# A change to a kernel

A Trainium2 kernel in raw Bass. Each change is traced through the code before it is run; then its result is given, and at the end why.

## The inputs

From the reference program:

~~~python
kernel_name = 'mk_adaln_attn_ffn_d1_seqx_r4_6756a5'
~~~

The reference program's inputs, by name, type and shape:

~~~text
x: float32 [64, 64, 512]
itok_B_0_7: int32 [64]
fside_8xS_0: float32 [8, 64]
itok_B_1_198: int32 [64]
L0_cond_weights: float32 [8, 64, 64]
L0_attn_Wq: float32 [512, 512]
L0_attn_Wk: float32 [512, 512]
L0_attn_Wv: float32 [512, 512]
L0_attn_Wo: float32 [512, 512]
L0_cond2_weights: float32 [200, 64, 64]
L0_ffn_w_up: float32 [1024, 512]
L0_ffn_w_down: float32 [512, 1024]
~~~

## The kernel

This version passes the check below. Parts that the changes do not touch are left out, as marked.

~~~python
from contextlib import ExitStack
import concourse.bass as bass
from concourse import mybir
ALU = mybir.AluOpType
ACT = mybir.ActivationFunctionType
AX = mybir.AxisListType
F32 = mybir.dt.float32
F32R = mybir.dt.float32r
BF16 = mybir.dt.bfloat16
I32 = mybir.dt.int32
RADD = bass.bass_isa.ReduceOp.add
P = 128
B, T, D = 64, 64, 512
H, DH = 16, 32
FF = 1024
NPAIR = B // 2
KC = D // P
FC = FF // P
HC = P // DH
GT = 2 * P
AHEAD = 4
MAGIC = 12582912.0
QB = 127.0
# ... lines 24 to 26 left out
def adaln_attn_ffn(nc, x, idx1, bias_table, idx2, w1, wqT, wkT, wvT, woT, w2, upT, downT, cst, out):
    ctx = ExitStack()
    with ctx:
        def sb(name, shape, dt=F32):
            return ctx.enter_context(nc.sbuf_tensor(name, shape, dt))
        def sem(name):
            return ctx.enter_context(nc.semaphore(name))
        names = ["wk", "wq", "wv", "wo"]
        w_hi = {n: sb(f"{n}_hi", [P, KC, D], F32R) for n in names}
        w_lo = {n: sb(f"{n}_lo", [P, KC, D], F32R) for n in names}
        up_w = sb("up_w", [P, KC, FF], BF16)
        down_w = sb("down_w", [P, FC, D], BF16)
        cst_sb = sb("cst_sb", [P, N_CST])
        alibi = cst_sb[:, 0:H * T].rearrange("p (h k) -> p h k", h=H)
        had = cst_sb[:, H * T:H * T + P]
# ... lines 42 to 48 stand in the diff
        x_in = sb("x_in", [P, 2, D])
        w1_in = sb("w1_in", [P, 2, T])
        bias_in = sb("bias_in", [P, 2, P])
        x_res = sb("x_res", [P, 2, D])
        w2_in = sb("w2_in", [P, 2, T])
        h_sum = sb("h_sum", [P, 2, KC, P])
        h_hi = sb("h_hi", [P, 2, KC, GT], F32R)
        h_lo = sb("h_lo", [P, 2, KC, GT], F32R)
        kT = sb("kT", [P, 2, KC, GT])
        qT = sb("qT", [P, 2, KC, GT])
        v_kd = sb("v_kd", [P, 4, 2, KC // 2, P])
        k_bd = sb("k_bd", [P, 2, KC, 2, P])
        s = sb("s", [P, 2, H, T])
        srow = sb("srow", [P, 3, H])
        pT = sb("pT", [P, 2, KC, P])
        oT_hi = sb("oT_hi", [P, KC, P], F32R)
        oT_lo = sb("oT_lo", [P, KC, P], F32R)
# ... lines 66 to 73 stand in the diff
        sq_hi = sb("sq_hi", [P, FC, P], F32R)
        sq_lo = sb("sq_lo", [P, FC, P], F32R)
        hid = sb("hid", [P, 2, FC, P])
        hid_odd = sb("hid_odd", [P, FC // 2, P])
# ... lines 78 to 83 stand in the diff
        wsum = sb("wsum", [P, 2, 6])
# ... lines 85 to 90 stand in the diff
        s_cst = sem("s_cst")
        p_alibi = sem("p_alibi")
# ... lines 93 to 99 stand in the diff
        s_wlo = sem("s_wlo")
        s_fraw = [sem(f"s_fraw{i}") for i in range(2)]
        a_fsum = sem("a_fsum")
# ... lines 103 to 114 left out
        s_s = sem("s_s")
        s_pt = sem("s_pt")
        s_pv = sem("s_pv")
# ... lines 118 to 124 stand in the diff
        s_scale = sem("s_scale")
        s_down = sem("s_down")
        a_hhi = sem("a_hhi")
        a_qk = sem("a_qk")
        a_v = sem("a_v")
        a_exp = sem("a_exp")
        a_pt = sem("a_pt")
# ... lines 132 to 138 stand in the diff
        a_odd = sem("a_odd")
        d_h = sem("d_h")
        d_hadr = sem("d_hadr")
        d_alibi = sem("d_alibi")
        d_max = sem("d_max")
# ... lines 144 to 155 stand in the diff
        d_fly = sem("d_fly")
        d_colmax = sem("d_colmax")
        d_max2 = sem("d_max2")
# ... lines 159 to 165 left out
        d_g = sem("d_g")
        d_out = sem("d_out")
        d_hlo1 = sem("d_hlo1")
# ... lines 169 to 175 stand in the diff
        def pair(p):
            return 0 <= p < NPAIR
        def jobs_done(c, n):
            return N_JOBS + min(4 * c + n + 1, LAST_JOB)
        def next_group(c):
            return 4 * c < LAST_JOB
        def ring(c, n):
            return bank[2 + (7 * c + n) % 2]
        def cond_out(ps):
            return ps[:, :].rearrange("p (e n) -> p e n", e=2)[:, :, 0:KC * T].rearrange("p e (m t) -> p e m t", m=KC)
        def h_out(c):
            return cond_out((ps67, ps45)[c % 2] if c < AHEAD else ps01)
        pv_out = ps67[:, :].rearrange("p (b n) -> p b n", b=2)[:, :, 0:2 * P].rearrange("p b (a t) -> p b a t", a=KC // 2)
# ... lines 189 to 194 left out
        def ffn_half(n, half):
            return (up_w, down_w)[n][:].rearrange("p a b -> p (a b)")[:, half * HALF:(half + 1) * HALF]
        def butterflies(eng, src, dst, st, done):
# ... lines 198 to 200 left out
            for n, op in enumerate((ALU.add, ALU.subtract)):
# ... lines 202 to 204 left out
        STAGES = {"wk": [(k_bd, 0, KC)], "wq": [(s, 0, KC)], "wv": [(v_kd, 0, KC)], "wo": [(x1, 0, 2), (gT, 2, 3), (gT2, 3, 4)]}
        def part(w, k0, k1):
            return w[:, k0:k1, :].rearrange("p a b -> p (a b)")
        JOBS = [("wk", m) for m in range(KC)] + [("wq", m) for m in range(KC)]
# ... lines 209 to 213 left out
        def load_w1_bias(eng, sl, index):
            for e, b in enumerate(index):
                r = slice(e * T, e * T + T)
                eng.dma_start(w1_in[r, sl, :], w1[bass.ds(b, 1)].rearrange("a c d -> (a c) d")).then_inc(s_cin1[sl], 16)
                eng.dma_start(bias_in[:, sl, r], bias_table[bass.ds(b, 1), :].broadcast_to([P, T])).then_inc(s_cin1[sl], 16)
# ... lines 219 to 224 left out
        def _(sp):
# ... lines 226 to 255 left out
            for c in range(N_STEP):
                if pair(c + 6):
                    load_cond1(c + 6, c + 5)
                if pair(c - 3):
                    sp.wait_ge(d_out, c - 2)
# ... lines 261 to 264 left out
            sp.wait_ge(s_stored[0], 16 * (NPAIR // 2))
            sp.wait_ge(s_stored[1], 16 * (NPAIR // 2))
        @block.tensor
        def _(pe):
            def condition(dst, tokens, w):
                for m in range(KC):
                    for e in range(2):
                        r = slice(e * T, e * T + T)
                        for f in range(2):
                            n = m * P + f * T
                            mm = pe.matmul(dst[f * T:f * T + T, e, m, :], tokens[r, n:n + T], w[r, :], start=True, stop=True)
                return mm
            def cond1(c):
                condition(h_out(c), x_in[:, c % 2, :], w1_in[:, c % 2, :]).then_inc(s_h, 1)
            def split_product(dst, lhs, rhs):
                parts = [(0, 0), (0, 1), (1, 0)]
                for k in range(KC):
                    for n, (a, b) in enumerate(parts):
                        mm = pe.matmul(dst, lhs(a, k), rhs(b, k), start=(k == 0 and n == 0),
                                       stop=(k == KC - 1 and n == 2))
                return mm
# ... lines 286 to 290 left out
            def keep_clock(n, bf, dst=bank[0]):
                for _ in range(n):
                    pe.matmul(dst, bf[:, 0:P], bf[:, 0:512], start=True, stop=True)
            def scores(c):
                pe.wait_ge(a_qk, N_JOBS + 8 * (c // 2))
                pe.wait_ge(a_kbd, c + 1)
                for m in range(KC):
                    for r in range(2):
                        rows = slice(r * T, r * T + T)
                        for e in range(2):
                            t0 = (c % 2) * P + e * T
                            dst = bank[r][e * T:e * T + T, :].rearrange("q (a h b k) -> q a b h k", a=2, h=2, b=2)
                            mm = pe.matmul(dst[:, m // 2, m % 2], qT[rows, (c // 2) % 2, m, t0:t0 + T],
                                           k_bd[rows, c % 2, m, :, e * T:e * T + T], start=True, stop=True)
                        if m == KC - 1:
                            mm.then_inc(s_s, 1)
            def qk(c, n):
                job = 4 * c + n
                if job % N_JOBS == 0:
                    pe.wait_ge(p_hlo, c + 4)
                if n == 0 and c >= 3:
# ... lines 312 to 329 stand in the diff
                              lambda b, k: w[b][:, k, :]).then_inc(s_v, 1)
            def w_total(n):
                pe.wait_ge(s_cst, 16)
                pe.wait_ge(s_fsum, 3 * n + 1)
                pe.matmul(ps_total, wsum[:, n, 5:6].broadcast_to([P, P]), had[:, 0:1], start=True, stop=True).then_inc(s_ftotal, 1)
            def turn_p(c, r):
                if r == 0 and pair(c + AHEAD):
                    pe.wait_ge(d_h, c + AHEAD + 1)
                pe.wait_ge(p_pn, 2 * c + r + 1)
                for m in range(KC):
                    j = 8 * r + 2 * m
                    mm = pe.transpose(bank[r][:, m * P:(m + 1) * P],
                                      s[:, c % 2, j:j + 2, :].rearrange("p h k -> p (h k)"), ident)
# ... lines 343 to 349 stand in the diff
                        n = a * P + e * T
                        for j in range(HC):
                            d = slice(j * DH, j * DH + DH)
                            for b in range(2):
                                rows = slice(b * T, b * T + T)
                                mm = pe.matmul(bank[6 + b][d, n:n + T], v_kd[rows, c % 4, e, a, d],
                                               pT[rows, j // 2, 2 * a + j % 2, e * T:e * T + T], start=True, stop=True)
                mm.then_inc(s_pv, 1)
            def o_product(c):
                if c == 0:
                    pe.wait_ge(s_wlo, 4)
                pe.wait_ge(d_olo, c + 1)
# ... lines 362 to 368 stand in the diff
            def cond2(c):
# ... lines 370 to 389 stand in the diff
                if f == 0:
                    pe.wait_ge(s_fready, 2)
                for m in range(4 * half, 4 * half + 4):
                    for k in range(KC):
                        mm = pe.matmul(ps45[:, m * P:(m + 1) * P], up_w[:, k, m * P:(m + 1) * P], q1T[:, k, :],
                                       start=(k == 0), stop=(k == KC - 1))
                mm.then_inc(s_up, 1)
            def hadamard2(f, half):
                if f == 0:
                    pe.wait_ge(d_hadr, 1)
                pe.wait_ge(d_sqlo, 2 * f + half + 1)
                for part in (sq_hi, sq_lo):
                    mm = pe.matmul(bank[4 + half], had_r[:, :], part[:, 4 * half:4 * half + 4, :].rearrange("p a b -> p (a b)"),
                                   start=part is sq_hi, stop=part is sq_lo)
                mm.then_inc(s_f2, 1)
            def turn_max(f):
                pe.wait_ge(d_colmax, f + 1)
                pe.transpose(ps_max, hid_max[:, :], ident).then_inc(s_maxt, 1)
            def spread_scale(f):
                pe.wait_ge(d_scale2, f + 1)
                pe.matmul(ps_scale, sc2[:, f % 2, 4:5].broadcast_to([P, P]), ident, start=True, stop=True).then_inc(s_scale, 1)
            def down(f):
                if f == 0:
                    pe.wait_ge(s_fready, 4)
# ... lines 414 to 421 stand in the diff
                    pe.wait_ge(d_out, f - 1)
                for k in range(FC):
# ... lines 424 to 430 stand in the diff
            def next_cond1(c):
                pe.wait_ge(s_cin1[c % 2], (c // 2 + 3) * 80)
                pe.wait_ge(d_h, c + AHEAD)
                pe.wait_ge(d_alibi, 2 * c + 2)
                cond1(c + AHEAD)
            def first_job():
                for n, (w, h) in enumerate(((w_hi, h_hi), (w_lo, h_hi), (w_hi, h_lo))):
# ... lines 438 to 440 left out
                    for k in range(KC):
                        mm = pe.matmul(bank[2][:, 0:GT], w["wk"][:, k, 0:P], h[:, 0, k, :], start=(n == 0 and k == 0),
                                       stop=(n == 2 and k == KC - 1))
# ... lines 444 to 450 stand in the diff
            for job in range(1, 8):
                if job % KC == 0:
                    pe.wait_ge(s_wlo, job // KC + 1)
                if job >= 2:
                    pe.wait_ge(a_qk, job - 1)
                qk_job(0, job, bank[2 + job % 2])
                if job >= 6:
                    first_cond1(job - 4)
            for c in range(N_STEP):
# ... lines 460 to 467 left out
                if c == NPAIR + 2:
                    keep_clock(10, up_w[:, 0, :])
                if pair(c - 3):
                    down(c - 3)
                if c == NPAIR + 1:
                    keep_clock(6, up_w[:, 0, :])
                if c == 1:
                    qk(1, 0)
                if pair(c - 1):
                    o_product(c - 1)
# ... lines 478 to 521 stand in the diff
                rows = src.rearrange("(k p) n -> p k n", p=P)
                for t, k0, k1 in STAGES[name]:
                    act.dma_start(flat(t).rearrange("p (k n) -> p k n", k=k1 - k0), rows[:, k0:k1, :]).then_inc(s_wraw[name], 16)
            def split_w(name):
                act.wait_ge(s_wraw[name], 16 * len(STAGES[name]))
                for t, k0, k1 in STAGES[name]:
                    ins = act.activation(part(w_hi[name], k0, k1), flat(t), ACT.Copy)
                ins.then_inc(a_whi, 1)
            def copy_hi(c):
                act.wait_ge(d_h, c + 1)
                act.activation(h_hi[:, (c // 2) % 2, :, (c % 2) * P:(c % 2) * P + P], h_sum[:, c % 2],
                               ACT.Copy).then_inc(a_hhi, 1)
            def copy_qk(count, group, job, src):
                act.wait_ge(s_qk, count)
                name, m = JOBS[job]
                act.activation((kT if name == "wk" else qT)[:, group % 2, m, :], src[:, 0:GT], ACT.Copy).then_inc(a_qk, 1)
            def copy_next_qk(c, n):
                job = 4 * c + n
                copy_qk(N_JOBS + job + 1, 1 + job // N_JOBS, job % N_JOBS, ring(c, (QK0, QK1, QK2, QK3)[n]))
            def copy_v(c):
                act.wait_ge(s_v, c + 1)
                blocks = ring(c, VAL).rearrange("t (a b n) -> t a b n", b=2, n=P)
                for e in range(2):
                    for b in range(2):
                        ins = act.activation(v_kd[b * T:b * T + T, c % 4, e], blocks[e * T:e * T + T, :, b, :], ACT.Copy)
                ins.then_inc(a_v, 1)
            def spread_k(c):
                act.wait_ge(a_qk, N_JOBS * (c // 2) + KC)
                t = slice((c % 2) * P, (c % 2) * P + P)
                for h in range(2):
                    ins = act.activation(k_bd[:, c % 2, :, h, :], kT[:, (c // 2) % 2, :, t], ACT.Copy, scale=slot_mask[:, h:h + 1])
                ins.then_inc(a_kbd, 1)
            def exp(c, half):
                act.wait_ge(d_max, 2 * c + half + 1)
                for j in range(8 * half, 8 * half + 8):
                    ins = act.activation(s[:, c % 2, j, :], s[:, c % 2, j, :], ACT.Exp, bias=srow[:, 0, j:j + 1], scale=-1.0,
                                         accum_out=srow[:, 1, j:j + 1])
                ins.then_inc(a_exp, 1)
            def copy_pt(c, r):
                act.wait_ge(s_pt, 2 * c + r + 1)
                act.activation(pT[:, r].rearrange("p a b -> p (a b)"), bank[r], ACT.Copy).then_inc(a_pt, 1)
            def copy_o(c):
                act.wait_ge(s_pv, c + 1)
# ... lines 565 to 574 stand in the diff
                act.wait_ge(s_up, 2 * f + half + 1)
                act.activation(half_of(sq, half), bank[4 + half], ACT.Relu).then_inc(a_relu, 1)
            def square(f, half):
                act.wait_ge(a_relu, 2 * f + half + 1)
                act.activation(half_of(sq, half), half_of(sq, half), ACT.Square).then_inc(a_sq, 1)
            def square_hi(f, half):
                act.wait_ge(a_sq, 2 * f + half + 1)
                act.activation(half_of(sq_hi, half), half_of(sq, half), ACT.Copy).then_inc(a_sqhi, 1)
            def copy_odd(f, half):
                act.wait_ge(s_f2, 2 * f + half + 1)
                odd = ps_f2[:, 4 * half:4 * half + 4].rearrange("p (a two) t -> p a two t", two=2)[:, :, 1]
                act.activation(hid_odd[:, 2 * half:2 * half + 2, :], odd, ACT.Copy).then_inc(a_odd, 1)
# ... lines 587 to 589 left out
            def w_round(n, half):
                act.wait_ge(s_fsum, 3 * n + 3)
                st = ffn_stage(n, half)
# ... lines 593 to 599 stand in the diff
            act.wait_ge(s_cin1[1], 80)
            load_w("wq", wqT)
            load_w("wv", wvT)
# ... lines 603 to 606 left out
            copy_qk(1, 0, 0, bank[2])
# ... lines 608 to 610 left out
            for job in range(1, 4):
                copy_qk(job + 1, 0, job, bank[2 + job % 2])
            act.wait_ge(s_mask, 1)
            act.wait_ge(s_wlo, 1)
            spread_k(0)
            for job in range(4, 8):
                copy_qk(job + 1, 0, job, bank[2 + job % 2])
                if job == 6:
                    copy_hi(2)
            copy_hi(3)
# ... lines 621 to 626 stand in the diff
                    relu(c - 2, 0)
                    square(c - 2, 0)
                    relu(c - 2, 1)
# ... lines 630 to 634 left out
                if pair(c):
                    exp(c, 0)
# ... lines 637 to 671 stand in the diff
                if c == 1:
# ... lines 673 to 679 stand in the diff
                    dve.tensor_copy(part(w_hi[name], k0, k1), flat(t)).then_inc(d_whi, 1)
            def lo_part(name, hi_done, count):
                dve.wait_ge(hi_done, count)
                for t, k0, k1 in STAGES[name]:
                    ins = dve.tensor_tensor(part(w_lo[name], k0, k1), flat(t), part(w_hi[name], k0, k1).bitcast(F32), ALU.subtract)
                ins.then_inc(s_wlo, 1)
            def w_abs_sum(n, half):
                dve.wait_ge(s_fraw[half], 16 * (n + 1))
                dve.tensor_reduce(wsum[:, n, half:half + 1], ffn_stage(n, half), AX.X, ALU.add,
                                  apply_absolute_value=True).then_inc(d_fsum, 1)
            def add_bias(c):
                dve.wait_ge(s_h, c + 1)
                b = bias_in[:, c % 2, :].rearrange("p (e t) -> p e t", e=2).unsqueeze(2).broadcast_to([P, 2, KC, T])
                dve.tensor_tensor(by_batch(h_sum[:, c % 2]), h_out(c), b, ALU.add).then_inc(d_h, 1)
            def w_total(n):
                dve.wait_ge((d_fsum, a_fsum)[n], 2)
                dve.tensor_tensor(wsum[:, n, 5:6], wsum[:, n, 0:1], wsum[:, n, 1:2], ALU.add).then_inc(s_fsum, 1)
            def w_scale(n):
                dve.wait_ge(s_ftotal, n + 1)
                dve.tensor_scalar(wsum[:, n, 3:4], ps_total, 1.0 / (D * FF), EPS, ALU.mult, ALU.max).then_inc(s_fsum, 1)
                dve.wait_ge(s_fsum, 3 * n + 2)
                dve.reciprocal(wsum[:, n, 4:5], wsum[:, n, 3:4]).then_inc(s_fsum, 1)
            def clip_low(n, half):
                dve.wait_ge(a_fround, 2 * n + half + 1)
                dve.tensor_scalar(ffn_half(n, half), ffn_stage(n, half), MAGIC, -1.0, ALU.subtract, ALU.max).then_inc(s_fclip, 1)
# ... lines 705 to 709 left out
            def add_alibi(c, half):
                hs = slice(8 * half, 8 * half + 8)
                dve.wait_ge(s_s, 2 * c + half + 1)
                dve.scalar_tensor_tensor(s[:, c % 2, hs, :].rearrange("p h k -> p (h k)"), bank[half], -DH ** -0.5,
                                         alibi[:, hs, :].rearrange("p h k -> p (h k)"), ALU.mult, ALU.subtract).then_inc(d_alibi, 1)
            def row_max(c, half):
                hs = slice(8 * half, 8 * half + 8)
                dve.wait_ge(d_alibi, 2 * c + half + 1)
                dve.tensor_reduce(srow[:, 0, hs], s[:, c % 2, hs, :], AX.X, ALU.min).then_inc(d_max, 1)
            def exp_recip(c, half):
                hs = slice(8 * half, 8 * half + 8)
                dve.wait_ge(a_exp, 2 * c + half + 1)
                dve.reciprocal(srow[:, 2, hs], srow[:, 1, hs]).then_inc(d_recip, 1)
            def split_o(c):
                dve.wait_ge(a_ohi, c + 1)
                dve.tensor_tensor(by_bank(oT_lo[:]), pv_out, by_bank(oT_hi[:].bitcast(F32)), ALU.subtract).then_inc(d_olo, 1)
            def add_x(c):
                dve.wait_ge(s_wo, c + 1)
                dve.wait_ge(s_cin2[c % 2], (c - c % 2) * 24 + 48)
# ... lines 729 to 737 stand in the diff
            def invert1(f):
                dve.wait_ge(d_lim1, f + 1)
                dve.reciprocal(sc1[:, f % 2, 2:3], sc1[:, f % 2, 1:2]).then_inc(d_inv1, 1)
            def scale1(f):
                dve.wait_ge(d_inv1, f + 1)
                dve.tensor_scalar(sc1[:, f % 2, 3:4], sc1[:, f % 2, 2:3], QB, D ** -0.5, ALU.mult, ALU.mult).then_inc(d_scale1, 1)
            def back1(f):
                dve.tensor_scalar(sc1[:, f % 2, 4:5], sc1[:, f % 2, 1:2], wsum[:, 0, 3:4], 1.0 / QB, ALU.mult, ALU.mult).then_inc(d_back1, 1)
            def fold1(f):
# ... lines 747 to 759 stand in the diff
                dve.tensor_tensor(sq_lo[:, ms, :], sq[:, ms, :], sq_hi[:, ms, :].bitcast(F32),
                                  ALU.subtract).then_inc(d_sqlo, 1)
            def fly0(f, half):
# ... lines 763 to 766 left out
                for n, op in enumerate((ALU.add, ALU.subtract)):
# ... lines 768 to 774 left out
            def col_max(f):
                dve.wait_ge(d_fly, 8 * f + 8)
                dve.tensor_reduce(hid_max[:, :], hid[:, 0].rearrange("p m t -> p t m"), AX.X, ALU.max,
                                  apply_absolute_value=True).then_inc(d_colmax, 1)
            def max2(f):
                dve.wait_ge(s_maxt, f + 1)
                dve.tensor_reduce(sc2[:, f % 2, 0:1], ps_max, AX.X, ALU.max).then_inc(d_max2, 1)
            def limit2(f):
                dve.wait_ge(d_fold1, f + 1)
                dve.wait_ge(d_max2, f + 1)
                dve.tensor_scalar(sc2[:, f % 2, 2:3], sc2[:, f % 2, 0:1], sc2[:, f % 2, 1:2], EPS, ALU.mult, ALU.max).then_inc(d_lim2, 1)
            def invert2(f):
                dve.wait_ge(d_lim2, f + 1)
                dve.reciprocal(sc2[:, f % 2, 3:4], sc2[:, f % 2, 2:3]).then_inc(d_inv2, 1)
            def scale2(f):
                dve.wait_ge(d_inv2, f + 1)
                dve.tensor_scalar(sc2[:, f % 2, 4:5], sc2[:, f % 2, 3:4], sc2[:, f % 2, 1:2], QB, ALU.mult, ALU.mult).then_inc(d_scale2, 1)
            def back2(f):
                dve.tensor_scalar(sc2[:, f % 2, 5:6], sc2[:, f % 2, 2:3], wsum[:, 1, 3:4], 1.0 / QB, ALU.mult, ALU.mult).then_inc(d_back2, 1)
            def apply_scale2(f):
                dve.wait_ge(s_scale, f + 1)
                dve.tensor_tensor(hid[:, 1], hid[:, 0], ps_scale.unsqueeze(1).broadcast_to([P, FC, P]), ALU.mult).then_inc(d_scaled, 1)
            def round2(f):
                dve.wait_ge(d_scaled, f + 1)
                dve.tensor_scalar(q2, hid[:, 1], MAGIC, MAGIC, ALU.add, ALU.subtract).then_inc(d_round2, 1)
            def clip2(f):
                dve.wait_ge(d_round2, f + 1)
                dve.tensor_scalar(q2T[:], q2, QB, -QB, ALU.min, ALU.max).then_inc(d_q2t, 1)
            def add_out(f):
                sl = f % 2
                dve.wait_ge(s_down, f + 1)
                dve.wait_ge(d_back2, f + 1)
                if f >= 2:
                    dve.wait_ge(s_stored[sl], (f - sl) * 8)
                dve.scalar_tensor_tensor(out_sb[:, sl, :], ring(f + 3, DOWN), sc2[:, sl, 5:6], x1[:, sl, :],
                                         ALU.mult, ALU.add).then_inc(d_out, 1)
# ... lines 811 to 814 left out
            dve.wait_ge(a_hhi, 2)
            dve.tensor_tensor(h_lo[:, 0, :, P:GT], h_sum[:, 1], h_hi[:, 0, :, P:GT].bitcast(F32), ALU.subtract).then_inc(d_hlo1, 1)
# ... lines 817 to 823 stand in the diff
                dve.wait_ge(p_hlo, 2)
                if c == 3:
                    dve.wait_ge(d_hlo1, 1)
                add_bias(c)
            w_total(0)
# ... lines 829 to 860 stand in the diff
                    dve.wait_ge(d_g, 2)
# ... lines 862 to 874 stand in the diff
                    dve.wait_ge(p_hlo, c + 3)
                    add_bias(c + AHEAD)
# ... lines 877 to 908 stand in the diff
                    hi_part("wo")
                    lo_part("wo", d_whi, 4)
# ... lines 911 to 916 left out
        def _(pool):
            def split_lo(c, count=1):
                pool.wait_ge(a_hhi, c + 1)
                dst = (slice(None), (c // 2) % 2, slice(None), slice((c % 2) * P, (c % 2) * P + P))
                pool.tensor_tensor(h_lo[dst], h_sum[:, c % 2], h_hi[dst].bitcast(F32), ALU.subtract).then_inc(p_hlo, count)
            def normalize(c, half):
                hs = slice(8 * half, 8 * half + 8)
                pool.wait_ge(d_recip, 2 * c + half + 1)
                pool.tensor_tensor(s[:, c % 2, hs, :], s[:, c % 2, hs, :], srow[:, 2, hs].unsqueeze(2).broadcast_to([P, 8, T]),
                                   ALU.mult).then_inc(p_pn, 1)
            split_lo(0, 2)
            pool.wait_ge(s_cst, 16)
            pool.tensor_tensor(slot_mask[:, :], head_mask[:, 0:2], head_mask[:, 2:4], ALU.add).then_inc(s_mask, 1)
# ... lines 930 to 937 left out
            def turn_g(f):
                pool.wait_ge(a_g, f + 1)
# ... lines 940 to 948 stand in the diff
                if pair(c + AHEAD):
                    split_lo(c + AHEAD)
# ... lines 951 to 953 left out
def _constants():
# ... lines 955 to 957 left out
    bias = np.where(k <= q, 1.0, 0.0)[:, None, :] * slopes[None, :, None] * (k - q)[:, None, :]
    bias = np.where((k <= q)[:, None, :], bias, -1e30).reshape(P, H * T)
    had = np.ones((1, 1))
    while had.shape[0] < P:
        had = np.block([[had, had], [had, -had]])
    mask = (np.arange(P)[:, None] // DH == np.arange(HC)[None, :])
    return np.concatenate([bias, had, np.eye(P), mask], axis=1).astype(np.float32)
def kernel(**inputs):
# ... lines 966 to 974 left out
    for name in _ORDER:
        a = _np.asarray(inputs[name])
        if name == "x":
            a = a.reshape(B * T, D)
# ... lines 979 to 982 left out
    o = nc.dram_tensor("out_0_dram", (B * T, D), F32, kind="ExternalOutput").ap()
    adaln_attn_ffn(nc, *args, o)
    r = _run(nc, [arrays], core_ids=[0])
    return r.results[0]["out_0_dram"].reshape(B, T, D)
~~~

## The check

Each version is built for the chip and then run in the instruction-level simulator with its race detector on. The run must end, and the outputs must be finite and agree with the reference within bounds. A version can fail by a data race, a semaphore race, a deadlock, NaN or inf, wrong values, a read of memory that it has not written, or a refusal by the build. The simulator fills memory that was never written with NaN and refuses most reads of bytes that still belong to an earlier tile.

## Change 1, to the kernel above

~~~diff
--- before.py
+++ after.py
@@ -42,7 +42,6 @@
         ident = cst_sb[:, H * T + P:H * T + 2 * P]
         head_mask = cst_sb[:, H * T + 2 * P:]
         slot_mask = sb("slot_mask", [P, 2])
-        ident_bf = sb("ident_bf", [P, P], BF16)
         had_r = sb("had_r", [P, P], F32R)
         idx_sb = sb("idx_sb", [1, 2 * B], I32)
         first_act = sb("first_act", [P, 1])
@@ -66,8 +65,10 @@
         x1 = sb("x1", [P, 2, D])
         gT = sb("gT", [P, KC, P])
         gT2 = sb("gT2", [P, KC, P])
-        y1 = sb("y1", [P, D])
-        q1 = sb("q1", [P, D], BF16)
+        g_hi = sb("g_hi", [P, KC, P], F32R)
+        g_lo = sb("g_lo", [P, KC, P], F32R)
+        y_max = sb("y_max", [P, P])
+        q1 = sb("q1", [P, KC, P], BF16)
         q1T = sb("q1T", [P, KC, P], BF16)
         late = sb("late", [P, HALF])
         sq = late[:, 0:FF].rearrange("p (m t) -> p m t", m=FC)
@@ -78,6 +79,7 @@
         hid_max = sb("hid_max", [P, P])
         q2 = hid_odd[:].rearrange("p m t -> p (m t)").bitcast(BF16).rearrange("p (m t) -> p m t", m=FC)
         q2T = sb("q2T", [P, FC, P], BF16)
+        zeros = q2T[:].rearrange("p m t -> p (m t)")
         out_sb = late[:, FF:HALF].rearrange("p (s n) -> p s n", s=2)
         sc1 = sb("sc1", [P, 2, 6])
         sc2 = sb("sc2", [P, 2, 6])
@@ -85,6 +87,7 @@
         ps01, ps23, ps45, ps67 = [ctx.enter_context(nc.psum_tensor(f"bank{i}{i + 1}", [P, 1024], F32)) for i in (0, 2, 4, 6)]
         bank = [ps[:, n * 512:n * 512 + 512] for ps in (ps01, ps23, ps45, ps67) for n in range(2)]
         ps_max, ps_scale, ps_total = bank[5][:, 0:P], bank[5][:, P:2 * P], bank[5][:, 2 * P:2 * P + 1]
+        ps_max1, ps_scale1 = bank[4][:, 0:P], bank[4][:, P:2 * P]
         ps_f2 = ps45[:, :].rearrange("p (m t) -> p m t", m=FC)
         s_idx1 = sem("s_idx1")
         s_idx2 = sem("s_idx2")
@@ -93,7 +96,6 @@
         s_alibi = sem("s_alibi")
         s_mask = sem("s_mask")
         s_zero = sem("s_zero")
-        s_identb = sem("s_identb")
         s_wraw = {n: sem(f"s_{n}_raw") for n in names}
         a_whi = sem("a_whi")
         d_whi = sem("d_whi")
@@ -118,7 +120,8 @@
         s_wo = sem("s_wo")
         s_g = sem("s_g")
         s_f1 = sem("s_f1")
-        s_q1t = sem("s_q1t")
+        s_maxt1 = sem("s_maxt1")
+        s_scale1 = sem("s_scale1")
         s_up = sem("s_up")
         s_f2 = sem("s_f2")
         s_maxt = sem("s_maxt")
@@ -132,7 +135,8 @@
         a_kbd = sem("a_kbd")
         a_ohi = sem("a_ohi")
         a_g = sem("a_g")
-        a_y1 = sem("a_y1")
+        a_ghi = sem("a_ghi")
+        a_y = sem("a_y")
         a_relu = sem("a_relu")
         a_sq = sem("a_sq")
         a_sqhi = sem("a_sqhi")
@@ -144,12 +148,14 @@
         d_recip = sem("d_recip")
         d_olo = sem("d_olo")
         d_x1 = sem("d_x1")
+        d_colmax1 = sem("d_colmax1")
         d_max1 = sem("d_max1")
         d_lim1 = sem("d_lim1")
         d_inv1 = sem("d_inv1")
         d_scale1 = sem("d_scale1")
         d_back1 = sem("d_back1")
         d_fold1 = sem("d_fold1")
+        d_scaled1 = sem("d_scaled1")
         d_q1 = sem("d_q1")
         d_q1t = sem("d_q1t")
         d_sqlo = sem("d_sqlo")
@@ -169,7 +175,8 @@
         p_hlo = sem("p_hlo")
         p_pn = sem("p_pn")
         p_g = sem("p_g")
-        DOWN, WO, QK0, VAL, QK1, QK2, QK3 = range(7)
+        p_glo = sem("p_glo")
+        DOWN, WO, QK0, QK1, VAL, QK2, QK3 = range(7)
         N_STEP = NPAIR + 3
         N_JOBS = 2 * KC
         LAST_JOB = 4 * (NPAIR - 2)
@@ -312,18 +319,23 @@
                     pe.wait_ge(d_out, c - 2)
                 elif n == 0 and c >= 1:
                     pe.wait_ge(a_qk, jobs_done(c - 1, 2))
-                if n == 1:
+                elif n == 0:
+                    pe.wait_ge(a_v, 1)
+                if n == 1 and c >= 1:
+                    pe.wait_ge(d_x1, c)
+                if n == 2:
+                    pe.wait_ge(a_qk, jobs_done(c, 1))
+                if n == 3:
                     pe.wait_ge(a_qk, jobs_done(c, 0))
-                if n == 2:
                     pe.wait_ge(a_v, c + 1)
-                if n == 3:
-                    pe.wait_ge(a_qk, jobs_done(c, 1))
                 qk_job(1 + job // N_JOBS, job % N_JOBS, ring(c, (QK0, QK1, QK2, QK3)[n]))
             def v_product(c):
                 if c == 0:
                     pe.wait_ge(s_wlo, 3)
+                elif next_group(c):
+                    pe.wait_ge(a_qk, jobs_done(c, 0))
                 else:
-                    pe.wait_ge(d_x1, c)
+                    pe.wait_ge(d_out, c - 2)
                 w, h = (w_hi["wv"], w_lo["wv"]), (h_hi, h_lo)
                 t = slice((c % 2) * P, (c % 2) * P + P)
                 split_product(ring(c, VAL), lambda a, k: h[a][:, (c // 2) % 2, k, t],
@@ -343,7 +355,7 @@
                 mm.then_inc(s_pt, 1)
             def pv(c):
                 if c >= 1:
-                    pe.wait_ge(a_y1, c)
+                    pe.wait_ge(a_y, c)
                 pe.wait_ge(a_pt, 2 * c + 2)
                 for a in range(KC // 2):
                     for e in range(2):
@@ -362,7 +374,7 @@
                 if next_group(c):
                     pe.wait_ge(a_qk, jobs_done(c, 3))
                 else:
-                    pe.wait_ge(d_out, c - 2)
+                    pe.wait_ge(a_v, c + 1)
                 w, o = (w_hi["wo"], w_lo["wo"]), (oT_hi, oT_lo)
                 split_product(ring(c + 1, WO), lambda a, k: o[a][:, k, :],
                               lambda b, k: w[b][:, k, :]).then_inc(s_wo, 1)
@@ -370,20 +382,20 @@
                 pe.wait_ge(d_x1, c + 1)
                 condition(cond_out(ps67), x1[:, c % 2, :], w2_in[:, c % 2, :]).then_inc(s_g, 1)
             def hadamard1(f):
-                if f == NPAIR - 1:
-                    pe.wait_ge(d_g, 4)
-                else:
-                    pe.wait_ge(p_g, 4 * f + 4)
-                for m in range(KC):
-                    mm = pe.matmul(bank[6][:, m * P:(m + 1) * P], gT[:, m, :], had, start=True, stop=True)
+                if f == 0:
+                    pe.wait_ge(d_hadr, 1)
+                pe.wait_ge(a_ghi, f + 1)
+                pe.wait_ge(p_glo, f + 1)
+                for part in (g_hi, g_lo):
+                    mm = pe.matmul(bank[6], had_r[:, :], part[:].rearrange("p a b -> p (a b)"),
+                                   start=part is g_hi, stop=part is g_lo)
                 mm.then_inc(s_f1, 1)
-            def turn_q1(f):
-                if f == 0:
-                    pe.wait_ge(s_identb, 1)
-                pe.wait_ge(d_q1, f + 1)
-                for m in range(KC):
-                    mm = pe.transpose(bank[4].bitcast(BF16)[:, m * P:(m + 1) * P], q1[:, m * P:(m + 1) * P], ident_bf[:, :])
-                mm.then_inc(s_q1t, 1)
+            def turn_max1(f):
+                pe.wait_ge(d_colmax1, f + 1)
+                pe.transpose(ps_max1, y_max[:, :], ident).then_inc(s_maxt1, 1)
+            def spread_scale1(f):
+                pe.wait_ge(d_scale1, f + 1)
+                pe.matmul(ps_scale1, sc1[:, f % 2, 3:4].broadcast_to([P, P]), ident, start=True, stop=True).then_inc(s_scale1, 1)
             def up(f, half):
                 if half == 0:
                     pe.wait_ge(d_q1t, f + 1)
@@ -414,8 +426,6 @@
                 pe.wait_ge(d_q2t, f + 1)
                 if next_group(f + 2):
                     pe.wait_ge(a_qk, jobs_done(f + 2, 2))
-                elif pair(f + 2):
-                    pe.wait_ge(a_v, f + 3)
                 elif pair(f + 1):
                     pe.wait_ge(d_x1, f + 2)
                 else:
@@ -424,7 +434,7 @@
                     mm = pe.matmul(ring(f + 3, DOWN), q2T[:, k, :], down_w[:, k, :], start=(k == 0), stop=(k == FC - 1))
                 mm.then_inc(s_down, 1)
             pe.wait_ge(s_zero, 1)
-            keep_clock(27, y1[:, :].bitcast(BF16))
+            keep_clock(27, zeros)
             def first_cond1(c):
                 pe.wait_ge(s_cin1[c % 2], 80 * (c // 2 + 1))
                 cond1(c)
@@ -444,7 +454,7 @@
                 mm.then_inc(s_qk, 1)
             first_cond1(0)
             first_cond1(1)
-            keep_clock(7, y1[:, :].bitcast(BF16), bank[3])
+            keep_clock(7, zeros, bank[3])
             pe.wait_ge(s_wlo, 1)
             pe.wait_ge(a_hhi, 2)
             first_job()
@@ -478,44 +488,47 @@
                 if pair(c - 2):
                     hadamard2(c - 2, 0)
                     hadamard2(c - 2, 1)
+                if c == 1:
+                    qk(1, 1)
+                if pair(c - 1):
+                    cond2(c - 1)
                 if next_group(c) and c != 1:
                     qk(c, 0)
-                if pair(c + AHEAD) and c > 0:
+                    qk(c, 1)
+                if pair(c + AHEAD):
                     next_cond1(c)
-                if pair(c - 1):
-                    cond2(c - 1)
                 if pair(c) and c > 0:
                     v_product(c)
-                if c == 0:
-                    next_cond1(c)
-                if next_group(c):
-                    qk(c, 1)
                 if c == 1:
                     w_total(1)
                 if c == NPAIR:
                     keep_clock(12, up_w[:, 0, :])
-                if pair(c - 1):
-                    hadamard1(c - 1)
                 if c == NPAIR + 1:
                     keep_clock(22, up_w[:, 0, :])
                 if pair(c - 2):
                     turn_max(c - 2)
-                if pair(c):
-                    turn_p(c, 0)
+                if pair(c - 1):
+                    hadamard1(c - 1)
                 if next_group(c):
                     qk(c, 2)
-                if pair(c):
-                    turn_p(c, 1)
+                if c == NPAIR:
+                    keep_clock(6, up_w[:, 0, :])
+                if pair(c - 1):
+                    turn_max1(c - 1)
+                if pair(c):
+                    turn_p(c, 0)
                 if c >= NPAIR:
                     keep_clock(5, up_w[:, 0, :])
                 if pair(c - 2):
                     spread_scale(c - 2)
+                if pair(c):
+                    turn_p(c, 1)
                 if next_group(c):
                     qk(c, 3)
+                if pair(c - 1):
+                    spread_scale1(c - 1)
                 if pair(c):
                     pv(c)
-                if pair(c - 1):
-                    turn_q1(c - 1)
         @block.scalar
         def _(act):
             def load_w(name, src):
@@ -565,10 +578,20 @@
                 act.activation(by_bank(oT_hi[:]), pv_out, ACT.Copy).then_inc(a_ohi, 1)
             def copy_g(c):
                 act.wait_ge(s_g, c + 1)
+                if c >= 1:
+                    act.wait_ge(d_q1, c)
                 act.activation(by_batch(gT[:]), cond_out(ps67), ACT.Copy).then_inc(a_g, 1)
-            def scale_y1(f):
-                act.wait_ge(d_scale1, f + 1)
-                act.activation(y1[:, :], bank[6], ACT.Copy, bias=MAGIC, scale=sc1[:, f % 2, 3:4]).then_inc(a_y1, 1)
+            def split_g(f):
+                if f == NPAIR - 1:
+                    act.wait_ge(d_g, 4)
+                else:
+                    act.wait_ge(p_g, 4 * f + 4)
+                if f >= 1:
+                    act.wait_ge(s_f1, f)
+                act.activation(g_hi[:], gT[:], ACT.Copy).then_inc(a_ghi, 1)
+            def copy_y(f):
+                act.wait_ge(s_f1, f + 1)
+                act.activation(gT[:].rearrange("p a b -> p (a b)"), bank[6], ACT.Copy).then_inc(a_y, 1)
             def half_of(t, half):
                 return t[:, 4 * half:4 * half + 4, :].rearrange("p a b -> p (a b)")
             def relu(f, half):
@@ -593,7 +616,7 @@
                 act.activation(st, st, ACT.Copy, bias=MAGIC, scale=wsum[:, n, 4:5]).then_inc(a_fround, 1)
             load_w("wk", wkT)
             act.wait_ge(s_zero, 1)
-            act.activation(first_act[:, :], y1[:, 0:1], ACT.Copy)
+            act.activation(first_act[:, :], zeros[:, 0:1], ACT.Copy)
             act.wait_ge(s_idx1, 16)
             load_w1_bias(act, 1, first_index(act, 1))
             act.wait_ge(s_cin1[0], 80)
@@ -621,6 +644,8 @@
             w_round(0, 0)
             w_round(0, 1)
             for c in range(N_STEP):
+                if pair(c + 1):
+                    spread_k(c + 1)
                 if c == 2:
                     act.wait_ge(s_fclip, 3)
                 if pair(c - 2):
@@ -637,35 +662,37 @@
                 if pair(c - 2):
                     copy_odd(c - 2, 0)
                     copy_odd(c - 2, 1)
-                if next_group(c):
+                if c == 0:
+                    act.wait_ge(s_wlo, 3)
+                    copy_v(0)
+                if c == 1:
+                    copy_next_qk(1, 0)
+                    copy_next_qk(1, 1)
+                if pair(c - 1):
+                    copy_g(c - 1)
+                if next_group(c) and c != 1:
                     copy_next_qk(c, 0)
                 if pair(c):
                     exp(c, 1)
                 if c == 1:
                     w_abs_sum(1, 1)
-                if pair(c - 1):
-                    copy_g(c - 1)
-                if pair(c):
-                    if c == 0:
-                        act.wait_ge(s_wlo, 3)
+                if next_group(c) and c != 1:
+                    copy_next_qk(c, 1)
+                if pair(c - 1):
+                    split_g(c - 1)
+                if pair(c) and c > 0:
                     copy_v(c)
-                if next_group(c):
-                    copy_next_qk(c, 1)
                 if c == 1:
                     w_round(1, 0)
+                if pair(c - 1):
+                    copy_y(c - 1)
                 if pair(c + AHEAD):
                     copy_hi(c + AHEAD)
-                if pair(c + 1):
-                    spread_k(c + 1)
                 if pair(c):
                     copy_pt(c, 0)
-                if pair(c - 1):
-                    scale_y1(c - 1)
+                    copy_pt(c, 1)
                 if next_group(c):
                     copy_next_qk(c, 2)
-                if pair(c):
-                    copy_pt(c, 1)
-                if next_group(c):
                     copy_next_qk(c, 3)
                 if pair(c):
                     copy_o(c)
@@ -673,7 +700,7 @@
                     w_round(1, 1)
         @block.vector
         def _(dve):
-            dve.memset(y1[:, 0:2 * P], 0.0).then_inc(s_zero, 1)
+            dve.memset(zeros[:, 0:4 * P], 0.0).then_inc(s_zero, 1)
             def hi_part(name):
                 dve.wait_ge(s_wraw[name], 16 * len(STAGES[name]))
                 for t, k0, k1 in STAGES[name]:
@@ -729,9 +756,13 @@
                 if c >= 2:
                     dve.wait_ge(d_out, c - 1)
                 dve.tensor_tensor(x1[:, c % 2, :], ring(c + 1, WO), x_res[:, c % 2, :], ALU.add).then_inc(d_x1, 1)
+            def col_max1(f):
+                dve.wait_ge(a_y, f + 1)
+                dve.tensor_reduce(y_max[:, :], gT[:].rearrange("p m t -> p t m"), AX.X, ALU.max,
+                                  apply_absolute_value=True).then_inc(d_colmax1, 1)
             def max1(f):
-                dve.wait_ge(s_f1, f + 1)
-                dve.tensor_reduce(sc1[:, f % 2, 0:1], bank[6], AX.X, ALU.max, apply_absolute_value=True).then_inc(d_max1, 1)
+                dve.wait_ge(s_maxt1, f + 1)
+                dve.tensor_reduce(sc1[:, f % 2, 0:1], ps_max1, AX.X, ALU.max).then_inc(d_max1, 1)
             def limit1(f):
                 dve.wait_ge(d_max1, f + 1)
                 dve.tensor_scalar(sc1[:, f % 2, 1:2], sc1[:, f % 2, 0:1], D ** -0.5, EPS, ALU.mult, ALU.max).then_inc(d_lim1, 1)
@@ -747,13 +778,16 @@
                 dve.wait_ge(d_back1, f + 1)
                 dve.tensor_scalar(sc2[:, f % 2, 1:2], sc1[:, f % 2, 4:5], sc1[:, f % 2, 4:5], FF ** -0.5,
                                   ALU.mult, ALU.mult).then_inc(d_fold1, 1)
+            def apply_scale1(f):
+                dve.wait_ge(s_scale1, f + 1)
+                dve.wait_ge(a_y, f + 1)
+                dve.tensor_tensor(gT[:], gT[:], ps_scale1.unsqueeze(1).broadcast_to([P, KC, P]), ALU.mult).then_inc(d_scaled1, 1)
             def round1(f):
-                dve.wait_ge(a_y1, f + 1)
-                dve.tensor_scalar(q1[:, :], y1[:, :], MAGIC, QB, ALU.subtract, ALU.min).then_inc(d_q1, 1)
-            def copy_q1t(f):
-                dve.wait_ge(s_q1t, f + 1)
-                dve.tensor_scalar(q1T[:].rearrange("p a b -> p (a b)"), bank[4].bitcast(BF16)[:, 0:D], -QB, None,
-                                  ALU.max).then_inc(d_q1t, 1)
+                dve.wait_ge(d_scaled1, f + 1)
+                dve.tensor_scalar(q1[:], gT[:], MAGIC, MAGIC, ALU.add, ALU.subtract).then_inc(d_q1, 1)
+            def clip1(f):
+                dve.wait_ge(d_q1, f + 1)
+                dve.tensor_scalar(q1T[:], q1[:], QB, -QB, ALU.min, ALU.max).then_inc(d_q1t, 1)
             def square_lo(f, half):
                 dve.wait_ge(a_sqhi, 2 * f + half + 1)
                 ms = slice(4 * half, 4 * half + 4)
@@ -817,7 +851,6 @@
             lo_part("wq", a_whi, 1)
             lo_part("wv", a_whi, 2)
             dve.wait_ge(s_cst, 16)
-            dve.tensor_copy(ident_bf[:, :], ident).then_inc(s_identb, 1)
             dve.tensor_copy(had_r[:, :], had).then_inc(d_hadr, 1)
             for c in range(2, 4):
                 w_abs_sum(0, c - 2)
@@ -829,32 +862,31 @@
             dve.wait_ge(p_alibi, 4)
             w_scale(0)
             for c in range(N_STEP):
-                if pair(c - 2):
-                    copy_q1t(c - 2)
+                if pair(c - 1):
+                    split_o(c - 1)
+                if pair(c):
+                    add_alibi(c, 0)
                 if pair(c - 3):
-                    clip2(c - 3)
-                if pair(c - 1):
-                    split_o(c - 1)
-                if pair(c):
-                    add_alibi(c, 0)
+                    back2(c - 3)
+                if pair(c - 2):
+                    fold1(c - 2)
+                if pair(c):
+                    row_max(c, 0)
                     add_alibi(c, 1)
-                    row_max(c, 0)
+                if pair(c - 3):
+                    add_out(c - 3)
+                if pair(c):
                     row_max(c, 1)
                 if c == 2:
                     clip_low(1, 1)
                 if pair(c - 2):
                     square_lo(c - 2, 0)
-                if pair(c - 3):
-                    add_out(c - 3)
-                if pair(c - 2):
                     square_lo(c - 2, 1)
                 if pair(c - 1):
                     add_x(c - 1)
                 if pair(c - 2):
                     fly0(c - 2, 0)
                     fly0(c - 2, 1)
-                if pair(c):
-                    exp_recip(c, 0)
                 if c == NPAIR:
                     dve.wait_ge(a_g, c)
                     butterflies(dve, gT[:], gT2[:], 0, d_g)
@@ -862,13 +894,16 @@
                     butterflies(dve, gT2[:], gT[:], 1, d_g)
                 if pair(c - 2):
                     fly1(c - 2)
-                    fold1(c - 2)
                     fly2(c - 2)
+                if pair(c):
+                    exp_recip(c, 0)
+                if pair(c - 2):
+                    col_max(c - 2)
                 if pair(c + AHEAD) and c > 0:
                     dve.wait_ge(p_hlo, c + 3)
                     add_bias(c + AHEAD)
                 if pair(c - 2):
-                    col_max(c - 2)
+                    max2(c - 2)
                 if pair(c):
                     exp_recip(c, 1)
                 if c == 0:
@@ -877,32 +912,30 @@
                 if c == 1:
                     w_total(1)
                     w_scale(1)
+                if pair(c - 2):
+                    limit2(c - 2)
+                    invert2(c - 2)
+                if pair(c - 1):
+                    col_max1(c - 1)
+                if pair(c - 2):
+                    scale2(c - 2)
                 if pair(c - 1):
                     max1(c - 1)
-                if pair(c - 2):
-                    max2(c - 2)
-                if pair(c - 1):
                     limit1(c - 1)
-                if pair(c - 2):
-                    limit2(c - 2)
-                if pair(c - 1):
                     invert1(c - 1)
-                if pair(c - 2):
-                    invert2(c - 2)
-                if pair(c - 1):
                     scale1(c - 1)
                 if pair(c - 2):
-                    scale2(c - 2)
-                if pair(c - 2):
-                    back2(c - 2)
+                    apply_scale2(c - 2)
+                if pair(c - 1):
+                    apply_scale1(c - 1)
+                    round1(c - 1)
+                    clip1(c - 1)
+                if pair(c - 2):
+                    round2(c - 2)
                 if pair(c - 1):
                     back1(c - 1)
                 if pair(c - 2):
-                    apply_scale2(c - 2)
-                if pair(c - 1):
-                    round1(c - 1)
-                if pair(c - 2):
-                    round2(c - 2)
+                    clip2(c - 2)
                 if c == 0:
                     clip_low(0, 0)
                     clip_low(0, 1)
@@ -940,9 +973,14 @@
                 butterflies(pool, gT[:], gT2[:], 0, p_g)
                 pool.wait_ge(p_g, 4 * f + 2)
                 butterflies(pool, gT2[:], gT[:], 1, p_g)
+            def split_g_lo(f):
+                pool.wait_ge(a_ghi, f + 1)
+                pool.tensor_tensor(g_lo[:], gT[:], g_hi[:].bitcast(F32), ALU.subtract).then_inc(p_glo, 1)
             for c in range(N_STEP):
                 if 0 <= c - 1 < NPAIR - 1:
                     turn_g(c - 1)
+                if pair(c - 1):
+                    split_g_lo(c - 1)
                 if pair(c):
                     normalize(c, 0)
                     normalize(c, 1)
~~~

### Trace

1. Hunks in order.
- SBUF: `ident_bf` and `y1` go. `g_hi`, `g_lo` [P,4,128] F32R and `y_max` [P,128] come. `q1` becomes [P,4,128]; `zeros` views `q2T`.
- PSUM: `ps_max1`, `ps_scale1` in bank 4.
- Semaphores: three go (`s_identb`, `s_q1t`, `a_y1`), seven come.
- Ring: the order becomes DOWN, WO, QK0, QK1, VAL, QK2, QK3, with new waits in `qk`, `v_product`, `o_product`, `down`.
- `hadamard1` keeps features on partitions; `turn_max1` and `spread_scale1` replace `turn_q1`.
- ACT: `split_g` and `copy_y` replace `scale_y1`; `spread_k(c+1)` moves to the top of the step.
- DVE: `col_max1`, `apply_scale1`, `clip1` are new; `clip2`, `back2`, `fold1`, `add_out` move.
- Pool: `split_g_lo`.

2. Space, in bytes per partition. Eight split weights 65536; up/down 16384; constants 5136; slot_mask, had_r, idx, first_act 1036: 88092. x_in, w1, bias, x_res, w2 10240; h_sum 4096: 102428. h_hi, h_lo, kT, qT, v_kd, k_bd, s 57344: 159772. srow 192, pT 4096, oT 4096, x1 4096: 172252. gT and gT2 4096, g_hi and g_lo 4096, y_max 512, q1 and q1T 2048: 183004. late 8192 (HALF is 2048), sq_hi and sq_lo 8192, hid 8192, hid_odd 2048, hid_max 512, q2T 2048, small 144: 212332. The Trainium skill's SBUF page gives about 208 KiB usable, about 212,800. About 500 bytes remain; rounding the small tensors to 32 bytes costs 116. It fits, narrowly.

3. `zeros`: the memset covers 512 bf16 columns, and `keep_clock` reads `bf[:, 0:512]`. The first overwrite is `clip2(0)` in step 2, far behind the PE reads through the score and product chains. Initialised and ordered.

4. Ring uses, bank 2+(7c+n)%2; each use must follow the drain of the use two places back.
- Step 0: VAL is index 4, bank 2. QK0 (2) is in bank 2 and waits `a_v` 1. QK1 (3) is in bank 3, last used by job 7; `scores` waits `a_qk` 8. The position of `scores(0)` and `v_product(0)` is in left-out lines. QK2 (5) waits QK1. QK3 (6) waits QK0 and `a_v`.
- Step 1: QK0 (9) waits jobs_done(0,2), index 5. WO (8) follows QK3(0). QK1 (10) waits `d_x1` 1. VAL (11) waits QK0. QK2 (12) waits QK1. QK3 (13) waits `a_v` 2.
- Step 3: DOWN (21) waits QK2(2), index 19. QK0 (23) waits `d_out` 1. QK1 (24) waits `d_x1` 3.
The middle trips close.

5. Does the tail fail? `next_group(30)` is false. VAL(30)=214 follows DOWN(30)=210: `d_out` 28 is `add_out(27)`. DOWN(31)=217 follows WO(30)=211: `d_x1` 30. WO(31)=218 follows VAL(30): `a_v` 31. VAL(31)=221 follows DOWN(31): `d_out` 29. DOWN(32)=224 follows WO(31): `d_x1` 31. WO(32)=225 follows VAL(31): `a_v` 32. DOWN(33)=231 follows WO(32): `d_x1` 32. DOWN(34)=238 follows DOWN(32): `d_out` 30. Every count matches.

6. Early `spread_k(c+1)`: it overwrites the slot that `scores(c-1)` read. ACT has passed `exp(c-1,1)`, which waits `d_max` 2c, and that rests on both `s_s` counts. For kT, c=1 needs `a_qk` 12 and step 0 ends at 12; c=3 needs 20 and step 2 ends at 20; c=30 needs 124 of 128. No self-wait.

7. gT now holds four values in turn. `copy_g(c)` waits `d_q1` c, the last read of the preceding pair. `split_g` waits `p_g` 4f+4, or `d_g` 4 for pair 31. `copy_y` waits `s_f1`, which rests on `p_glo`, so Pool has read gT. `apply_scale1` waits `a_y` and `s_scale1`; `round1` waits `d_scaled1`. g_hi is rewritten only after `s_f1` f, which implies the Pool read too, and g_lo after `a_ghi`.

8. Bank 4: could `turn_max1(c-1)` hit readers of the second Hadamard? It waits `d_colmax1`, after `fly0` and `col_max` on DVE and, through `a_y`, after `copy_odd` on ACT. `spread_scale1` waits `d_scale1`, behind `max1`. `up(f,0)` waits `d_q1t`, behind `apply_scale1(f)` and the preceding bank-5 `apply_scale2`. Bank 6: `copy_g` precedes `a_ghi`, then `hadamard1`, `copy_y`, and `pv` on `a_y` c. These readers and writers do not overlap.

9. Moved `clip2(c-2)`: it writes q2T while `down(c-3)` may read. `add_out(c-3)`, earlier in the same DVE step, waits `s_down` c-2. hid_odd: the next `copy_odd` waits `s_f2`, which rests on a later `d_sqlo`. q1T: `clip1(c-1)` comes behind `fly0` and its `s_f2`, later than `up(c-2)` on PE. x1: `add_out(c-3)` precedes `add_x(c-1)`.

10. Cycle hunt, step c. PE `qk0` and `qk1` need `d_out` and `d_x1`, both before `add_bias` on DVE. `next_cond1` then feeds `add_bias`. `v_product` needs `copy_next_qk(c,0)`, ahead of `exp(c,1)`. `turn_max` feeds `max2`. Pool does `turn_g` and `split_g_lo` before `normalize`, so `hadamard1`, `copy_y`, `col_max1`, `turn_max1`, `max1`, `scale1` advance. `turn_p(c,0)` then `spread_scale` feed `apply_scale2`; `spread_scale1` feeds `apply_scale1`. In step 1, ACT takes both QK copies before `copy_g(0)`, matching PE, and `w_total(1)` follows `exp(1,1)` without blocking it. In step 32 `d_g` needs only `a_g` 32. No cycle appears.

11. Values: had is symmetric, so had_r.T @ g gives [feature, m, token]; hi plus lo keeps precision. `col_max1` reduces over m, the transpose puts tokens on partitions, and `max1` reduces the features. The broadcast-by-ident product yields scale[token] in each column, multiplied over m. Adding and subtracting MAGIC rounds, and clipping to ±127 gives q1T in the layout `up` reads. DVE takes one PSUM input; fp32 transpose and F32R pairs are legal.

12. Weighing: no fault found. The riskiest new access is the gT reuse by `copy_g`, closed by `act.wait_ge(d_q1, c)`; the thin SBUF margin and left-out PE loop lines remain as doubt. The forecast is a pass.

Verdict before the run: it passes the check (chance of passing: 87 in 100).

### Result

The version passed the check.

## Why change 1 passed

A near version failed with a data race:

~~~text
PsumBankConflict: PSUM bank conflict (core 0): Activation READ(bank67) and the earlier DVE READ(bank67) both use PSUM bank 6, partitions 0-31, and nothing orders them: the earlier instruction is DVE instruction #44 and engine Activation is only synchronized with DVE instructions through #43.
Prior Instruction I-12436 : DVE TensorReduce wait:S[s_f1]>=1 out=[dt.float32@y_max_set:[[128, 128], [1, 128]]] in=[dt.float32@bank67_set:[[1024, 128], [1, 128], [128, 4]]] op=AluOpType.max axis=AxisListType.X apply_absolute_value=True  update:S[d_colmax1]++1
[cut]
~~~

From that version to this one:

~~~diff
--- before.py
+++ after.py
@@ -88,5 +88,5 @@
         bank = [ps[:, n * 512:n * 512 + 512] for ps in (ps01, ps23, ps45, ps67) for n in range(2)]
         ps_max, ps_scale, ps_total = bank[5][:, 0:P], bank[5][:, P:2 * P], bank[5][:, 2 * P:2 * P + 1]
-        ps_max1, ps_scale1 = bank[7][:, 2 * P:3 * P], bank[7][:, 3 * P:4 * P]
+        ps_max1, ps_scale1 = bank[4][:, 0:P], bank[4][:, P:2 * P]
         ps_f2 = ps45[:, :].rearrange("p (m t) -> p m t", m=FC)
         s_idx1 = sem("s_idx1")
@@ -357,5 +357,4 @@
                 if c >= 1:
                     pe.wait_ge(a_y, c)
-                    pe.wait_ge(d_colmax1, c)
                 pe.wait_ge(a_pt, 2 * c + 2)
                 for a in range(KC // 2):
@@ -759,6 +758,6 @@
                 dve.tensor_tensor(x1[:, c % 2, :], ring(c + 1, WO), x_res[:, c % 2, :], ALU.add).then_inc(d_x1, 1)
             def col_max1(f):
-                dve.wait_ge(s_f1, f + 1)
-                dve.tensor_reduce(y_max[:, :], bank[6].rearrange("p (m t) -> p t m", m=KC), AX.X, ALU.max,
+                dve.wait_ge(a_y, f + 1)
+                dve.tensor_reduce(y_max[:, :], gT[:].rearrange("p m t -> p t m"), AX.X, ALU.max,
                                   apply_absolute_value=True).then_inc(d_colmax1, 1)
             def max1(f):
~~~

The easiest place to break was bank 6 after `hadamard1`. Both ACT and DVE need its result, and both could start on `s_f1`. In this version only ACT reads that result from the bank: `copy_y` waits `s_f1`, copies `bank[6]` into `gT`, and increments `a_y`. `col_max1` then opens with `dve.wait_ge(a_y, f + 1)` and reduces `gT` in SBUF. `pv`, the next writer of bank 6, waits `a_y` c, so it follows that read.

In the near version `col_max1` waited `s_f1` and reduced `bank[6]` itself. The message names that DVE TensorReduce (`wait:S[s_f1]>=1`, DVE #44) against an Activation read of bank 6, with Activation synchronized only through #43. The Activation instruction is cut off; `copy_y(0)` is likely. The near version's extra `pe.wait_ge(d_colmax1, c)` held back only PE's write, not ACT's read.

The deciding rule is in the message, and the Trainium skill's PSUM page agrees: two engines on one bank and quadrant collide even when both only read, ScalarE with VectorE included. The near version also held `ps_max1` and `ps_scale1` in bank 7; the message does not show whether that would have failed. In bank 4 `turn_max1` is ordered by `d_colmax1`, which comes after the step's earlier DVE reads and, through `a_y`, after the earlier ACT reads.

The trace in hindsight. The forecast was right. Step 8 decided it: it follows bank 6 through `copy_g`, `hadamard1`, `copy_y` and `pv`, and uses `a_y` to order `turn_max1`. It does not say outright that `col_max1` reads `gT` instead of the bank, which is what the near version lacked. Recounted, step 2 gives 212332 bytes, about 500 below about 212,800, and the pass settles for the build that the kernel fits. Step 4 left open the position of `scores(0)` and `v_product(0)`, and step 10 also rested on a PE loop with lines left out; the result settles both for the simulator. Nothing was run on a chip.

To carry over. When a change gives a PSUM matmul result a second consumer on another engine, check that the two reads of that bank are ordered against each other, not just each after the matmul, or that the second reads an SBUF copy after the copy's own semaphore.
